# A change to a kernel

A Trainium2 kernel in Tile. Each change is traced through the code before it is run; then its result is given, and at the end why.

## The inputs

The reference program's inputs, by name, type and shape:

~~~text
L0_attn_x: float32 [2, 2048, 256]
L0_attn_w_attn: float32 [256, 768]
L0_attn_w_proj: float32 [256, 256]
L0_attn_lambda_q1: float32 [8]
L0_attn_lambda_q2: float32 [8]
L0_attn_lambda_k1: float32 [8]
L0_attn_lambda_k2: float32 [8]
L0_attn_gamma: float32 [16]
L0_ffn_gate_w: float32 [8, 256]
L0_ffn_beta: float32 [8]
L0_ffn_gate_proj_w: float32 [8, 256, 512]
L0_ffn_up_proj_w: float32 [8, 256, 512]
L0_ffn_down_proj_w: float32 [8, 512, 256]
L0_ffn_shared_gate_w: float32 [1, 256, 512]
L0_ffn_shared_up_w: float32 [1, 256, 512]
L0_ffn_shared_down_w: float32 [1, 512, 256]
L1_attn_in_proj_w: float32 [1024, 256]
L1_attn_conv_w: float32 [512, 1, 4]
L1_attn_conv_b: float32 [512]
L1_attn_x_proj_w: float32 [48, 512]
L1_attn_dt_proj_w: float32 [512, 16]
L1_attn_dt_proj_b: float32 [512]
L1_attn_A_log: float32 [512, 16]
L1_attn_D_skip: float32 [512]
L1_attn_out_proj_w: float32 [256, 512]
L1_ffn_k0: bool [512, 1024]
L1_ffn_k1: bool [1024, 1024]
L1_ffn_k2: bool [1024, 256]
L1_ffn_s0: float32 []
L1_ffn_s1: float32 []
L1_ffn_s2: float32 []
~~~

## The kernel

This version passes the check below.

~~~python
import math
from contextlib import ExitStack
import concourse.bass as bass
import concourse.tile as tile
from concourse import mybir
from concourse.masks import make_identity
from concourse._compat import with_exitstack
F32 = mybir.dt.float32
F32R = mybir.dt.float32r
BF16 = mybir.dt.bfloat16
U8 = mybir.dt.uint8
AF = mybir.ActivationFunctionType
ALU = mybir.AluOpType
AX = mybir.AxisListType
PSUM = bass.MemoryType.PSUM
DRAM = bass.MemoryType.DRAM
P = 128
EPS = 1e-5
LAMBDA_INIT = 0.8 - 0.6 * math.exp(-0.3 * (1 - 1))
MASKED = -(2.0**100)
def new(pool, shape, name, dtype=F32, **kw):
    return pool.tile(shape, dtype, name=name, tag=name, **kw)
def interleave(*sequences):
    order = []
    for k, steps in enumerate(sequences):
        n = len(steps)
        order += [((i + 0.5) / n, k, step) for i, step in enumerate(steps)]
    for _, _, step in sorted(order, key=lambda x: x[:2]):
        step()
@with_exitstack
def block_kernel(ctx: ExitStack, tc: tile.TileContext, t: dict, out: bass.AP):
    nc = tc.nc
    x = t["L0_attn_x"]
    B, S, C = x.shape
    NT = B * S
    NTILE = NT // P
    NBLK = NT // 512
    KC = C // P
    x_t = x.flatten_outer_dims().rearrange("(n p) c -> p n c", p=P)
    out_t = out.flatten_outer_dims().rearrange("(n p) c -> p n c", p=P)
    const = ctx.enter_context(tc.tile_pool(name="const", bufs=1))
    ident = new(const, [P, P], "ident")
    make_identity(nc, ident)
    eps = new(const, [P, 1], "eps")
    nc.gpsimd.memset(eps, EPS)
    accp = ctx.enter_context(tc.tile_pool(name="acc", bufs=1))
    acc = new(accp, [P, NTILE, C], "acc")
    for n in range(NBLK):
        eng = nc.sync if n % 2 == 0 else nc.scalar
        eng.dma_start(acc[:, 4 * n : 4 * n + 4, :], x_t[:, 4 * n : 4 * n + 4, :])
    stat = ctx.enter_context(tc.tile_pool(name="stat", bufs=1))
    mv = new(stat, [P, NTILE, 2], "mv")
    rstd = new(stat, [P, NTILE], "rstd")
    work = ctx.enter_context(tc.tile_pool(name="work", bufs=3))
    def layernorm_stats(n0, n1):
        for n in range(n0, n1):
            st = new(work, [P, nc.vector.BN_STATS_DIM], "bnst")
            nc.vector.bn_stats(st, acc[:, n, :])
            nc.vector.bn_aggr(mv[:, n, :], st)
        nc.scalar.activation(rstd[:, n0:n1], mv[:, n0:n1, 1], AF.Sqrt, bias=eps)
        nc.vector.reciprocal(rstd[:, n0:n1], rstd[:, n0:n1])
    def normalised_transpose(blk, dst, psum_pool, tag):
        xns = []
        for i in range(4):
            n = 4 * blk + i
            xn = new(work, [P, C], "xn", bufs=4)
            nc.vector.tensor_scalar(
                xn, acc[:, n, :], mv[:, n, 0:1], rstd[:, n : n + 1], ALU.subtract, ALU.mult
            )
            xns.append(xn)
        for k in range(KC):
            tp = new(psum_pool, [P, 512], tag)
            for i in range(4):
                nc.tensor.transpose(tp[:, i * P : (i + 1) * P], xns[i][:, k * P : (k + 1) * P], ident)
            if k % 2 == 0:
                nc.scalar.copy(dst[:, k, :], tp)
            else:
                nc.vector.tensor_copy(dst[:, k, :], tp)
    layer0 = ExitStack()
    xp = layer0.enter_context(tc.tile_pool(name="xnT", bufs=1))
    xnT = new(xp, [P, KC, NT], "xnT")
    with tc.tile_pool(name="ps_ln", bufs=4, space=PSUM) as ps:
        step = NTILE // 4
        for q in range(4):
            layernorm_stats(q * step, (q + 1) * step)
            for blk in range(q * step // 4, (q + 1) * step // 4):
                normalised_transpose(blk, xnT[:, :, blk * 512 : (blk + 1) * 512], ps, "tp")
    attention(tc, t, x, acc, xnT, ident, eps)
    w1p = ctx.enter_context(tc.tile_pool(name="w1", bufs=1, side="right"))
    w1 = load_layer1(tc, t, w1p)
    experts(tc, t, acc, xnT)
    layer0.close()
    step = NTILE // 4
    for q in range(4):
        layernorm_stats(q * step, (q + 1) * step)
    layer1(tc, t, B, S, acc, ident, w1, normalised_transpose, out_t)
def attention(tc, t, x, acc, xnT, ident, eps):
    nc = tc.nc
    B, S, C = x.shape
    KC = C // P
    NS = S // P
    NTB = S // 512
    HD = 8
    NG = C // (4 * HD)
    NH = NG * 2
    DV = 2 * HD
    NRING = 11
    R = 4 * HD
    with ExitStack() as ctx:
        wp = ctx.enter_context(tc.tile_pool(name="at_w", bufs=1))
        wqk = new(wp, [P, KC, 2 * C], "wqk")
        wv = new(wp, [P, KC, C], "wv")
        wo = new(wp, [P, KC, C], "wo")
        w_attn = t["L0_attn_w_attn"].rearrange("(k p) e -> p k e", p=P)
        nc.sync.dma_start(wqk, w_attn[:, :, : 2 * C])
        nc.scalar.dma_start(wv, w_attn[:, :, 2 * C :])
        nc.scalar.dma_start(wo, t["L0_attn_w_proj"].rearrange("(k p) e -> p k e", p=P))
        with tc.tile_pool(name="at_wl", bufs=1) as wl:
            gam = new(wl, [P, 1], "gam")
            nc.sync.dma_start(gam, t["gamma_rows"])
            for k in range(KC):
                nc.vector.tensor_scalar(
                    wo[:, k, :], wo[:, k, :], gam, 1.0 - LAMBDA_INIT, ALU.mult, ALU.mult
                )
            lv = new(wl, [P, 4, HD], "lv")
            for i, name in enumerate(("q1", "k1", "q2", "k2")):
                nc.sync.dma_start(lv[:, i, :], t[f"L0_attn_lambda_{name}"].partition_broadcast(P))
            lp = new(wl, [P, 2, HD], "lp")
            nc.vector.tensor_tensor(lp, lv[:, 0::2, :], lv[:, 1::2, :], ALU.mult)
            ls = new(wl, [P, 2], "ls")
            nc.vector.tensor_reduce(ls, lp, AX.X, ALU.add)
            nc.scalar.activation(ls, ls, AF.Exp)
            neglam = new(wp, [P, 1], "neglam")
            nc.vector.tensor_tensor(neglam, ls[:, 1:2], ls[:, 0:1], ALU.subtract)
            nc.vector.tensor_scalar(neglam, neglam, LAMBDA_INIT, None, ALU.subtract)
        identb = new(wp, [P, P], "identb", BF16)
        nc.vector.tensor_copy(identb, ident)
        mask_ts = new(wp, [P, P], "mask_ts", BF16)
        nc.gpsimd.memset(mask_ts, 0.0)
        nc.gpsimd.affine_select(
            out=mask_ts,
            in_=mask_ts,
            compare_op=ALU.is_ge,
            fill=MASKED,
            base=0,
            pattern=[[-1, P]],
            channel_multiplier=1,
        )
        kcs, qsts = [], []
        for i in range(NRING):
            kc = new(wp, [P, 2, 512], f"kc{i}", F32R)
            for r in (R, 64 + R):
                (nc.gpsimd if i % 2 else nc.vector).memset(kc[r : r + 1].bitcast(F32), 1.0)
            kcs.append(kc)
        for i in range(4):
            qsts.append(new(wp, [P, 2, 512], f"qst{i}", F32R))
        dp = ctx.enter_context(tc.tile_pool(name="at_d", bufs=1, space=DRAM))
        sp = ctx.enter_context(tc.tile_pool(name="at_s", bufs=2))
        ps1 = ctx.enter_context(tc.tile_pool(name="at_ps1", bufs=2, space=PSUM))
        ps2 = ctx.enter_context(tc.tile_pool(name="at_ps2", bufs=3, space=PSUM))
        psa = ctx.enter_context(tc.tile_pool(name="at_psa", bufs=1, space=PSUM))
        av = new(psa, [P, 512], "av")
        nc.vector.memset(av, 0.0)
        scratch = {
            (n, b): new(dp, [2 * NH, *dims, S], f"{n}d{b}")
            for n, dims in (("q", (HD, 2)), ("k", (2, HD)))
            for b in range(B)
        }
        def project_qk(b, T):
            cols = slice(b * S + T * 512, b * S + (T + 1) * 512)
            heads = P // HD
            def one(n, e):
                scale = 1.0 / HD if n == "q" else 1.0
                off = C if n == "k" else 0
                pt = new(ps1, [P, 2, 512], "s1")[:, 0]
                for k in range(KC):
                    nc.tensor.matmul(
                        pt,
                        wqk[:, k, off + e * P : off + (e + 1) * P],
                        xnT[:, k, cols],
                        start=(k == 0),
                        stop=(k == KC - 1),
                    )
                parts = new(sp, [P, 2, 512], "parts", F32R)
                nc.scalar.activation(parts[:, 0], pt, AF.Copy, scale=scale)
                nc.vector.scalar_tensor_tensor(
                    parts[:, 1], pt, scale, parts[:, 0].bitcast(F32), ALU.mult, ALU.subtract
                )
                dst = scratch[n, b][e * heads : (e + 1) * heads, :, :, T * 512 : (T + 1) * 512]
                for part in range(2):
                    d = dst[:, :, part] if n == "q" else dst[:, part]
                    nc.sync.dma_start(d, parts[:, part].bitcast(F32))
            return [lambda n=n, e=e: one(n, e) for e in range(KC) for n in "kq"]
        vas = {}
        def project_v(b, T):
            def one(i):
                if i == 0:
                    vas[b, T] = new(sp, [P, 4, NH, DV + 1], "va", bufs=NTB + 1)
                    nc.gpsimd.memset(vas[b, T][:, :, :, DV : DV + 1], 1.0)
                n = b * NS + 4 * T + i
                pt = new(ps1, [P, 2, 512], "s1")[:, 0]
                for k in range(KC):
                    nc.tensor.matmul(
                        pt[:, :C],
                        xnT[:, k, n * P : (n + 1) * P],
                        wv[:, k, :],
                        start=(k == 0),
                        stop=(k == KC - 1),
                    )
                nc.scalar.copy(
                    vas[b, T][:, i, :, 0:DV], pt[:, :C].rearrange("p (h d) -> p h d", d=DV)
                )
            return [lambda i=i: one(i) for i in range(4)]
        def load(grp):
            b, T, g = grp["b"], grp["T"], grp["g"]
            for c in grp["k"] + [grp["q"]]:
                for u, last in users[id(c)]:
                    assert u["at"] >= grp["at"] or u.get("through", -1) >= last
            for j in range(4):
                pair, r = j // 2, 64 * (j % 2)
                kd, qd = scratch["k", b][4 * g + j], scratch["q", b][4 * g + j]
                qd = qd[..., T * 512 : (T + 1) * 512].rearrange("d c n -> (d c) n")
                nc.sync.dma_start(
                    grp["q"][r : r + R, pair].bitcast(F32),
                    qd[None].to_broadcast([2, 2 * HD, 512]),
                )
                kd = kd.rearrange("a d n -> (a d) n")[:, None]
                for ch in range(T + 1):
                    nc.sync.dma_start(
                        grp["k"][ch][r : r + R, pair].bitcast(F32),
                        kd[:, :, ch * 512 : (ch + 1) * 512].to_broadcast([2 * HD, 2, 512]),
                    )
            grp["mpart"] = new(sp, [P, 4, 4, NTB], "mpart")
        def first_pass(grp):
            T = grp["T"]
            def scores(tt, ch, pair):
                last = ch == T
                width = (tt + 1) * P if last else 512
                pt = new(ps1, [P, 2, 512], "s1")
                for i in range(2):
                    r = 64 * i
                    nc.tensor.matmul(
                        pt[:, i, :width],
                        grp["q"][r : r + R, pair, tt * P : (tt + 1) * P],
                        grp["k"][ch][r : r + R, pair, :width],
                        start=True,
                        stop=not last,
                    )
                if last:
                    for i in range(2):
                        nc.tensor.matmul(
                            pt[:, i, tt * P : width], identb, mask_ts, start=False, stop=True
                        )
                nc.vector.tensor_reduce(
                    grp["mpart"][:, tt, 2 * pair : 2 * pair + 2, ch : ch + 1],
                    pt[:, :, :width],
                    AX.X,
                    ALU.max,
                )
            def reduce():
                grp["mneg"] = new(sp, [P, 4, 4], "mneg")
                nc.vector.tensor_reduce(
                    grp["mneg"], grp["mpart"][:, :, :, : T + 1], AX.X, ALU.max, negate=True
                )
            def turn():
                pt = new(ps1, [P, 2, 512], "s1")[:, 0]
                for tt in range(4):
                    nc.tensor.matmul(
                        pt[0:4, tt * P : (tt + 1) * P],
                        grp["mneg"][:, tt, :],
                        ident,
                        start=True,
                        stop=True,
                    )
                mrow = new(sp, [4, 512], "mrow", F32R)
                nc.scalar.copy(mrow, pt[0:4])
                for j in range(4):
                    r = 64 * (j % 2) + R
                    nc.sync.dma_start(
                        grp["q"][r : r + 1, j // 2].bitcast(F32), mrow[j : j + 1].bitcast(F32)
                    )
            steps = [
                lambda tt=tt, ch=ch, pair=pair: scores(tt, ch, pair)
                for ch in range(T + 1)
                for tt in range(4)
                for pair in range(2)
            ]
            return steps + [reduce, turn]
        def second_pass(grp):
            b, T, g = grp["b"], grp["T"], grp["g"]
            nst = 4 * T + 4
            def score(st, j):
                lo = max(0, st - 4 * T) * P
                if (g, st, j) == (0, 0, 0):
                    grp["out"]["ao"] = new(sp, [P, 4, NH, DV], "ao")
                if j == 0:
                    grp[st] = new(sp, [P, 4, 512], "pr")
                pr = grp[st]
                r, pair = 64 * (j % 2), j // 2
                pt = new(ps2, [P, 512], "s2")
                nc.tensor.matmul(
                    pt[:, lo:],
                    grp["k"][st // 4][r : r + R + 1, pair, (st % 4) * P : (st % 4 + 1) * P],
                    grp["q"][r : r + R + 1, pair, lo:],
                    start=True,
                    stop=True,
                )
                nc.scalar.activation(pr[:, j, lo:], pt[:, lo:], AF.Exp)
                if st >= 4 * T:
                    block = pr[:, j, lo : lo + P]
                    nc.gpsimd.affine_select(
                        out=block,
                        in_=block,
                        compare_op=ALU.is_ge,
                        fill=0.0,
                        base=0,
                        pattern=[[1, P]],
                        channel_multiplier=-1,
                    )
            def values(st):
                lo = max(0, st - 4 * T) * P
                pr = grp.pop(st)
                grp["through"] = st
                for j in range(4):
                    nc.tensor.matmul(
                        av[32 * j : 32 * j + DV + 1, lo:],
                        vas[b, st // 4][:, st % 4, 2 * g + j // 2, :],
                        pr[:, j, lo:],
                        start=(st == 0),
                        stop=(st == nst - 1),
                    )
            def copy():
                grp["avs"] = new(sp, [P, 512], "avs")
                nc.scalar.copy(grp["avs"], av)
            def turn():
                pt = new(ps1, [P, 2, 512], "s1")[:, 0]
                for tt in range(4):
                    nc.tensor.transpose(
                        pt[:, tt * P : (tt + 1) * P], grp["avs"][:, tt * P : (tt + 1) * P], ident
                    )
                pt = pt.rearrange("p (t j d) -> p t j d", t=4, j=4)
                r = new(sp, [P, 4, 4, 1], "r")
                nc.vector.reciprocal(r, pt[:, :, :, DV : DV + 1])
                nc.vector.tensor_scalar(r[:, :, 1::2, :], r[:, :, 1::2, :], neglam, None, ALU.mult)
                n = new(sp, [P, 4, 4, DV], "n")
                nc.vector.tensor_tensor(
                    n, pt[:, :, :, 0:DV], r.to_broadcast([P, 4, 4, DV]), ALU.mult
                )
                nc.gpsimd.tensor_tensor(
                    grp["out"]["ao"][:, :, 2 * g : 2 * g + 2, :], n[:, :, 0::2, :], n[:, :, 1::2, :], ALU.add
                )
            return nst, score, values, copy, turn
        def project_out(b, T, out):
            def scale():
                ao = out["ao"]
                sq = new(sp, [P, 4 * NH, DV], "sq", bufs=1)
                a = ao.rearrange("p n h d -> p (n h) d")
                nc.gpsimd.tensor_tensor(sq, a, a, ALU.mult)
                ms = new(sp, [P, 4 * NH], "ms", bufs=1)
                nc.vector.tensor_reduce(ms, sq, AX.X, ALU.add)
                nc.scalar.activation(ms, ms, AF.Sqrt, bias=eps, scale=1.0 / DV)
                nc.vector.reciprocal(ms, ms)
                nc.gpsimd.tensor_tensor(
                    a, a, ms[:, :, None].to_broadcast([P, 4 * NH, DV]), ALU.mult
                )
            oTs = {}
            def turn(i):
                pt = new(ps1, [P, 2, 512], "s1")
                for k in range(KC):
                    nc.tensor.transpose(
                        pt[:, 0, k * P : (k + 1) * P],
                        out["ao"][:, i].rearrange("p h d -> p (h d)")[:, k * P : (k + 1) * P],
                        ident,
                    )
                oTs[i] = new(sp, [P, KC * P], "oT")
                nc.scalar.copy(oTs[i], pt[:, 0, : KC * P])
            def project(i):
                pt = new(ps1, [P, 2, 512], "s1")[:, 0]
                for k in range(KC):
                    nc.tensor.matmul(
                        pt[:, :C],
                        oTs[i][:, k * P : (k + 1) * P],
                        wo[:, k, :],
                        start=(k == 0),
                        stop=(k == KC - 1),
                    )
                n = b * NS + 4 * T + i
                nc.vector.tensor_tensor(acc[:, n, :], acc[:, n, :], pt[:, :C], ALU.add)
            steps = [scale]
            for i in range(4):
                steps += [lambda i=i: turn(i), lambda i=i: project(i)]
            return steps
        LEAD, FETCH = 3, 2
        groups, at = [], 0
        for b in range(B):
            for T in range(NTB):
                for g in range(NG):
                    groups.append(dict(b=b, T=T, g=g, at=at, n=4 * T + 4))
                    at += 4 * T + 4
        users = {}
        beside = []
        def place(begin, end, steps):
            for i, step in enumerate(steps):
                beside.append((begin + (end - begin) * (i + 0.5) / len(steps), len(beside), step))
        ring = 0
        for i, grp in enumerate(groups):
            end = grp["at"] - LEAD
            begin = groups[i - 1]["at"] - LEAD if i else end - grp["n"]
            grp["q"] = qsts[i % 4]
            grp["k"] = [kcs[(ring + c) % NRING] for c in range(grp["T"] + 1)]
            ring += grp["T"] + 1
            for c, tile_ in enumerate(grp["k"]):
                users.setdefault(id(tile_), []).append((grp, 4 * c + 3))
            users.setdefault(id(grp["q"]), []).append((grp, grp["n"] - 1))
            place(begin - FETCH, begin - FETCH, [lambda grp=grp: load(grp)])
            place(begin, end, first_pass(grp))
            if grp["g"] == 0:
                b, T = grp["b"], grp["T"]
                grp["out"] = {}
                before = project_qk(b, T) + project_v(b, T)
                place(begin - FETCH - 2 - 2 * len(before), begin - FETCH - 2, before)
            else:
                grp["out"] = groups[i - 1]["out"]
            if grp["g"] == NG - 1:
                end = grp["at"] + grp["n"]
                place(end + 5, end + 14, project_out(grp["b"], grp["T"], grp["out"]))
        beside.sort(key=lambda x: x[:2])
        def until(time):
            while beside and beside[0][0] <= time:
                beside.pop(0)[2]()
        with tc.manual_schedule(engines={mybir.EngineType.PE}):
            tail = None
            for grp in groups:
                nst, score, values, copy, turn = second_pass(grp)
                for st in range(nst):
                    t0 = grp["at"] + st
                    until(t0)
                    score(st, 0)
                    until(t0 + 0.25)
                    score(st, 1)
                    score(st, 2)
                    if st:
                        values(st - 1)
                    elif tail is not None:
                        tail[0]()
                    if st == 1 and tail is not None:
                        tail[1]()
                        tail = None
                    score(st, 3)
                    until(t0 + 0.75)
                def last(values=values, copy=copy, nst=nst):
                    values(nst - 1)
                    copy()
                tail = last, turn
            tail[0]()
            tail[1]()
            until(math.inf)
def experts(tc, t, acc, xnT):
    nc = tc.nc
    KC, NT = xnT.shape[1], xnT.shape[2]
    NTILE, NBLK = NT // P, NT // 512
    E, C, M = t["L0_ffn_gate_proj_w"].shape
    MC = M // P
    with ExitStack() as ctx:
        rp = ctx.enter_context(tc.tile_pool(name="ex_r", bufs=1))
        wp = ctx.enter_context(tc.tile_pool(name="ex_w", bufs=2))
        hp = ctx.enter_context(tc.tile_pool(name="ex_h", bufs=2))
        ps = ctx.enter_context(tc.tile_pool(name="ex_ps", bufs=2, space=PSUM))
        def load(e):
            if e < E:
                srcs = [t[f"L0_ffn_{n}_proj_w"][e] for n in ("gate", "up", "down")]
            else:
                srcs = [t[f"L0_ffn_shared_{n}_w"][0] for n in ("gate", "up", "down")]
            wg = new(wp, [P, KC, M], "wg")
            wu = new(wp, [P, KC, M], "wu")
            wd = new(wp, [P, MC, C], "wd")
            for w, src in zip((wg, wu, wd), srcs):
                nc.sync.dma_start(w, src.rearrange("(k p) m -> p k m", p=P))
            return wg, wu, wd
        gw = new(rp, [P, KC, E], "gw")
        nc.sync.dma_start(gw, t["gate_wT"].rearrange("(k p) e -> p k e", p=P))
        beta = new(rp, [P, E], "beta")
        nc.sync.dma_start(beta, t["L0_ffn_beta"].partition_broadcast(P))
        loaded = load(0)
        pl = new(ps, [P, NTILE, E], "g")
        for n in range(NTILE):
            for k in range(KC):
                nc.tensor.matmul(
                    pl[:, n, :],
                    xnT[:, k, n * P : (n + 1) * P],
                    gw[:, k, :],
                    start=(k == 0),
                    stop=(k == KC - 1),
                )
        lb = new(rp, [P, NTILE, E], "lb")
        nc.vector.tensor_tensor(lb, pl, beta[:, None, :].to_broadcast([P, NTILE, E]), ALU.add)
        cw = new(rp, [P, NTILE, E], "cw")
        nc.scalar.activation(cw, pl, AF.Sigmoid)
        rank = new(rp, [P, NTILE, E], "rank")
        nc.vector.memset(rank, 0.0)
        for e in range(E):
            before = new(rp, [P, NTILE, E], "before", bufs=2)
            nc.vector.tensor_tensor(
                before[:, :, : e + 1],
                lb[:, :, e : e + 1].to_broadcast([P, NTILE, e + 1]),
                lb[:, :, : e + 1],
                ALU.is_gt,
            )
            if e + 1 < E:
                nc.vector.tensor_tensor(
                    before[:, :, e + 1 :],
                    lb[:, :, e : e + 1].to_broadcast([P, NTILE, E - e - 1]),
                    lb[:, :, e + 1 :],
                    ALU.is_ge,
                )
            nc.vector.tensor_tensor(rank, rank, before, ALU.add)
        nc.vector.scalar_tensor_tensor(cw, rank, 2.0, cw, ALU.is_lt, ALU.mult)
        def up(blk, wg, wu):
            cols = slice(blk * 512, (blk + 1) * 512)
            hT = new(hp, [P, MC, 512], "hT")
            for m in range(MC):
                pg = new(ps, [P, 512], "g")
                pu = new(ps, [P, 512], "u")
                for pt, w in ((pg, wg), (pu, wu)):
                    for k in range(KC):
                        nc.tensor.matmul(
                            pt,
                            w[:, k, m * P : (m + 1) * P],
                            xnT[:, k, cols],
                            start=(k == 0),
                            stop=(k == KC - 1),
                        )
                sg = new(hp, [P, 512], "sg", bufs=3)
                nc.scalar.activation(sg, pg, AF.Silu)
                nc.vector.tensor_tensor(hT[:, m, :], sg, pu, ALU.mult)
            return hT
        def down(e, blk, hT, wd):
            for i in range(4):
                n = 4 * blk + i
                po = new(ps, [P, C], "o", bufs=3)
                for m in range(MC):
                    nc.tensor.matmul(
                        po,
                        hT[:, m, i * P : (i + 1) * P],
                        wd[:, m, :],
                        start=(m == 0),
                        stop=(m == MC - 1),
                    )
                if e < E:
                    nc.vector.scalar_tensor_tensor(
                        acc[:, n, :], po, cw[:, n, e : e + 1], acc[:, n, :], ALU.mult, ALU.add
                    )
                else:
                    nc.vector.tensor_tensor(acc[:, n, :], acc[:, n, :], po, ALU.add)
        behind = None
        for e in range(E + 1):
            wg, wu, wd = loaded
            for blk in range(NBLK):
                hT = up(blk, wg, wu)
                if behind is not None:
                    down(*behind)
                behind = (e, blk, hT, wd)
                if blk == 0 and e < E:
                    loaded = load(e + 1)
        down(*behind)
def load_layer1(tc, t, pool):
    nc = tc.nc
    DI, N = t["L1_attn_A_log"].shape
    C = t["in_projT"].shape[0]
    R = t["dt_projT"].shape[0]
    KC, DC = C // P, DI // P
    F = t["L1_ffn_k1"].shape[0]
    FC = F // P
    w = {}
    w["in"] = new(pool, [P, KC, 2 * DI], "w_in")
    nc.sync.dma_start(w["in"], t["in_projT"].rearrange("(k p) e -> p k e", p=P))
    w["xp"] = new(pool, [P, DC, R + 2 * N], "w_xp")
    nc.sync.dma_start(w["xp"], t["x_projT"].rearrange("(k p) e -> p k e", p=P))
    w["dt"] = new(pool, [R, DI], "w_dt")
    nc.sync.dma_start(w["dt"], t["dt_projT"])
    w["out"] = new(pool, [P, DC, C], "w_out")
    nc.sync.dma_start(w["out"], t["out_projT"].rearrange("(k p) e -> p k e", p=P))
    w["conv"] = new(pool, [P, DC, 4], "w_conv")
    nc.sync.dma_start(w["conv"], t["L1_attn_conv_w"].rearrange("(k p) o j -> p k (o j)", p=P))
    for name, src in (("conv_b", "conv_b"), ("dt_b", "dt_proj_b"), ("D", "D_skip")):
        w[name] = new(pool, [P, DC, 1], f"w_{name}")
        nc.sync.dma_start(w[name], t[f"L1_attn_{src}"].rearrange("(k p o) -> p k o", p=P, o=1))
    w["A"] = new(pool, [P, DC, N], "w_A")
    nc.sync.dma_start(w["A"], t["L1_attn_A_log"].rearrange("(k p) s -> p k s", p=P))
    nc.scalar.activation(w["A"], w["A"], AF.Exp)
    nc.vector.tensor_scalar(w["A"], w["A"], -1.0, None, ALU.mult)
    w["s"] = new(pool, [P, 3], "w_s")
    for i in range(3):
        nc.sync.dma_start(w["s"][:, i : i + 1], t[f"L1_ffn_s{i}"].partition_broadcast(P))
    nc.vector.tensor_scalar(w["s"][:, 0:2], w["s"][:, 0:2], 2.0, None, ALU.mult)
    w["f0"] = new(pool, [P, KC, F], "w_f0")
    w["f1"] = new(pool, [P, FC, F], "w_f1")
    w["f2"] = new(pool, [P, FC, C], "w_f2")
    with tc.tile_pool(name="bits", bufs=2) as bp:
        b0 = new(bp, [P, 2 * KC, F], "b0", U8, bufs=1)
        nc.scalar.dma_start(b0, t["L1_ffn_k0"].rearrange("(k p) f -> p k f", p=P))
        for k in range(KC):
            nc.vector.tensor_tensor(w["f0"][:, k, :], b0[:, k, :], b0[:, KC + k, :], ALU.subtract)
            nc.gpsimd.tensor_scalar(w["f0"][:, k, :], w["f0"][:, k, :], 2.0, 0.0, ALU.mult, ALU.add)
        for name, src in (("f1", "L1_ffn_k1"), ("f2", "L1_ffn_k2")):
            n = w[name].shape[2]
            bits = t[src].rearrange("(k p) f -> p k f", p=P)
            for h in range(0, FC, 4):
                b1 = new(bp, [P, 4, n], f"b{name}", U8)
                nc.scalar.dma_start(b1, bits[:, h : h + 4, :])
                nc.gpsimd.tensor_scalar(
                    w[name][:, h : h + 4, :], b1, 2.0, -1.0, ALU.mult, ALU.add
                )
    return w
def layer1(tc, t, B, S, acc, ident, w, normalised_transpose, out_t):
    nc = tc.nc
    DI, N = t["L1_attn_A_log"].shape
    R = t["dt_projT"].shape[0]
    C = acc.shape[2]
    KC, DC = C // P, DI // P
    F = w["f1"].shape[2]
    FC = F // P
    L = 512
    NSEG = S // L
    with ExitStack() as ctx:
        xp = ctx.enter_context(tc.tile_pool(name="l1_x", bufs=1))
        hp = ctx.enter_context(tc.tile_pool(name="l1_h", bufs=2))
        bp = ctx.enter_context(tc.tile_pool(name="l1_b", bufs=3))
        fp = ctx.enter_context(tc.tile_pool(name="l1_f", bufs=1))
        dp = ctx.enter_context(tc.tile_pool(name="l1_d", bufs=2, space=DRAM))
        psy = ctx.enter_context(tc.tile_pool(name="l1_psy", bufs=1, space=PSUM))
        psf = ctx.enter_context(tc.tile_pool(name="l1_psf", bufs=2, space=PSUM))
        psm = ctx.enter_context(tc.tile_pool(name="l1_psm", bufs=2, space=PSUM))
        def sign_network(seg, xT):
            steps = []
            for half in range(2):
                cols = slice(half * 256, half * 256 + 256)
                h = {}
                def layer(src, dst, wname, nk, m, s, cols=None):
                    if m == 0:
                        h[dst] = new(fp, [P, FC, 256], dst)
                    pt = new(psf, [P, 256], "f")
                    for k in range(nk):
                        rhs = src[:, k, cols] if src is not None else h["h1"][:, k, :]
                        nc.tensor.matmul(
                            pt,
                            w[wname][:, k, m * P : (m + 1) * P],
                            rhs,
                            start=(k == 0),
                            stop=(k == nk - 1),
                        )
                    nc.scalar.activation(h[dst][:, m, :], pt, AF.Relu, scale=w["s"][:, s : s + 1])
                def last(i, half=half):
                    pt = new(psf, [P, 256], "f")
                    for k in range(FC):
                        nc.tensor.matmul(
                            pt,
                            h["h2"][:, k, i * P : (i + 1) * P],
                            w["f2"][:, k, :],
                            start=(k == 0),
                            stop=(k == FC - 1),
                        )
                    n = 4 * seg + 2 * half + i
                    nc.vector.scalar_tensor_tensor(
                        acc[:, n, :], pt, w["s"][:, 2:3], acc[:, n, :], ALU.mult, ALU.add
                    )
                steps += [
                    lambda m=m, c=cols, f=layer: f(xT, "h1", "f0", KC, m, 0, c) for m in range(FC)
                ]
                steps += [lambda m=m, f=layer: f(None, "h2", "f1", FC, m, 1) for m in range(FC)]
                steps += [lambda i=i, f=last: f(i) for i in range(2)]
            return steps
        carry = state = None
        for seg in range(B * NSEG):
            first = seg % NSEG == 0
            xT = new(xp, [P, KC, L], "xT")
            normalised_transpose(seg, xT, psm, "m")
            xc = new(xp, [P, DC, L + 3], "xc")
            if first:
                nc.gpsimd.memset(xc[:, :, 0:3], 0.0)
            else:
                nc.gpsimd.tensor_copy(xc[:, :, 0:3], carry)
            xs = new(xp, [P, DC, L], "xs")
            zs = new(xp, [P, DC, L], "zs")
            for c in range(2 * DC):
                pt = new(psm, [P, L], "m")
                for k in range(KC):
                    nc.tensor.matmul(
                        pt, w["in"][:, k, c * P : (c + 1) * P], xT[:, k, :],
                        start=(k == 0), stop=(k == KC - 1),
                    )
                if c < DC:
                    nc.scalar.copy(xc[:, c, 3:], pt)
                    nc.vector.tensor_scalar(
                        xs[:, c, :], xc[:, c, 0:L], w["conv"][:, c, 0:1], None, ALU.mult
                    )
                    for j in range(1, 4):
                        nc.vector.scalar_tensor_tensor(
                            xs[:, c, :], xc[:, c, j : j + L], w["conv"][:, c, j : j + 1],
                            xs[:, c, :], ALU.mult, ALU.add,
                        )
                    nc.scalar.activation(xs[:, c, :], xs[:, c, :], AF.Silu, bias=w["conv_b"][:, c, :])
                else:
                    nc.scalar.activation(zs[:, c - DC, :], pt, AF.Silu)
            carry = new(bp, [P, DC, 3], "carry")
            nc.gpsimd.tensor_copy(carry, xc[:, :, L:])
            pt = new(psm, [P, L], "m")
            for c in range(DC):
                nc.tensor.matmul(
                    pt[: R + 2 * N, :], w["xp"][:, c, :], xs[:, c, :],
                    start=(c == 0), stop=(c == DC - 1),
                )
            xd = new(xp, [R + 2 * N, L], "xd")
            nc.vector.tensor_copy(xd, pt[: R + 2 * N, :])
            bc = new(dp, [2, N, L], "bc")
            nc.sync.dma_start(bc.rearrange("o s l -> (o s) l"), xd[R:, :])
            dt = new(xp, [P, DC, L], "dt")
            dtx = new(xp, [P, DC, L], "dtx")
            for c0 in range(0, DC, 2):
                e = new(hp, [P, 2, L], "a")
                e1 = new(hp, [P, 2, L], "u")
                lg = new(hp, [P, 2, L], "h")
                for i in range(2):
                    c = c0 + i
                    pt = new(psm, [P, L], "m")
                    nc.tensor.matmul(
                        pt, w["dt"][:, c * P : (c + 1) * P], xd[0:R, :], start=True, stop=True
                    )
                    nc.scalar.activation(e[:, i, :], pt, AF.Abs, bias=w["dt_b"][:, c, :])
                    nc.vector.tensor_scalar(
                        dt[:, c, :], pt, w["dt_b"][:, c, :], 0.0, ALU.add, ALU.max
                    )
                nc.scalar.activation(e, e, AF.Exp, scale=-1.0)
                nc.gpsimd.tensor_scalar(e1, e, 1.0, 1.0, ALU.mult, ALU.add)
                nc.scalar.activation(lg, e1, AF.Ln)
                nc.vector.scalar_tensor_tensor(e1, e1, 1.0, e, ALU.subtract, ALU.subtract)
                d = dt[:, c0 : c0 + 2, :]
                nc.gpsimd.tensor_tensor(d, d, lg, ALU.add)
                nc.gpsimd.tensor_tensor(d, d, e1, ALU.subtract)
                nc.gpsimd.tensor_tensor(dtx[:, c0 : c0 + 2, :], d, xs[:, c0 : c0 + 2, :], ALU.mult)
            old, state = state, new(bp, [P, DC, N], "state", bufs=2)
            py = new(psy, [P, DC, L], "y")
            pending = []
            fill = sign_network(seg, xT)
            filled, total = 0, N * DC // 2
            def accumulate(s, c0, hc):
                for i in range(2):
                    nc.tensor.matmul(
                        py[:, c0 + i, :], ident, hc[:, i, :], start=(s == 0), stop=(s == N - 1)
                    )
            for s in range(N):
                bcs = new(bp, [P, 2, L], "bcs")
                nc.sync.dma_start(bcs, bc[:, s, :].partition_broadcast(P))
                for c0 in range(0, DC, 2):
                    a = new(hp, [P, 2, L], "a")
                    u = new(hp, [P, 2, L], "u")
                    h = new(hp, [P, 2, L], "h")
                    nc.gpsimd.tensor_tensor(
                        u, dtx[:, c0 : c0 + 2, :], bcs[:, 0:1, :].to_broadcast([P, 2, L]), ALU.mult
                    )
                    for i in range(2):
                        c = c0 + i
                        nc.scalar.activation(
                            a[:, i, :], dt[:, c, :], AF.Exp, scale=w["A"][:, c, s : s + 1]
                        )
                        nc.vector.tensor_tensor_scan(
                            h[:, i, :], a[:, i, :], u[:, i, :],
                            0.0 if first else old[:, c, s : s + 1], ALU.mult, ALU.add,
                        )
                    nc.gpsimd.tensor_copy(state[:, c0 : c0 + 2, s : s + 1], h[:, :, L - 1 : L])
                    nc.vector.tensor_tensor(
                        u, h, bcs[:, 1:2, :].to_broadcast([P, 2, L]), ALU.mult
                    )
                    if pending:
                        accumulate(*pending.pop(0))
                    pending.append((s, c0, u))
                    done = s * DC // 2 + c0 // 2 + 1
                    while filled < len(fill) * done // total:
                        fill[filled]()
                        filled += 1
            accumulate(*pending.pop(0))
            y = new(xp, [P, DC, L], "dtx")
            for c in range(DC):
                nc.vector.scalar_tensor_tensor(
                    y[:, c, :], xs[:, c, :], w["D"][:, c, :], py[:, c, :], ALU.mult, ALU.add
                )
                nc.gpsimd.tensor_tensor(y[:, c, :], y[:, c, :], zs[:, c, :], ALU.mult)
            for i in range(4):
                n = 4 * seg + i
                pt = new(psm, [P, L], "m")
                for c in range(DC):
                    nc.tensor.matmul(
                        pt[:, :C], y[:, c, i * P : (i + 1) * P], w["out"][:, c, :],
                        start=(c == 0), stop=(c == DC - 1),
                    )
                nc.vector.tensor_tensor(acc[:, n, :], acc[:, n, :], pt[:, :C], ALU.add)
            nc.sync.dma_start(
                out_t[:, 4 * seg : 4 * seg + 4, :], acc[:, 4 * seg : 4 * seg + 4, :]
            )
_AS_IS = [
    "L0_attn_x", "L0_attn_w_attn", "L0_attn_w_proj", "L0_attn_lambda_q1", "L0_attn_lambda_q2",
    "L0_attn_lambda_k1", "L0_attn_lambda_k2", "L0_ffn_beta", "L0_ffn_gate_proj_w",
    "L0_ffn_up_proj_w", "L0_ffn_down_proj_w", "L0_ffn_shared_gate_w", "L0_ffn_shared_up_w",
    "L0_ffn_shared_down_w", "L1_attn_conv_w", "L1_attn_conv_b", "L1_attn_dt_proj_b",
    "L1_attn_A_log", "L1_attn_D_skip",
]
_TRANSPOSED = {
    "gate_wT": "L0_ffn_gate_w",
    "in_projT": "L1_attn_in_proj_w",
    "x_projT": "L1_attn_x_proj_w",
    "dt_projT": "L1_attn_dt_proj_w",
    "out_projT": "L1_attn_out_proj_w",
}
def kernel(**inputs):
    import numpy as np
    import concourse.bacc as bacc
    from concourse.bass_utils import run_bass_kernel_spmd
    given = {k: np.asarray(v) for k, v in inputs.items()}
    laid = {k: given[k] for k in _AS_IS}
    for k, src in _TRANSPOSED.items():
        laid[k] = given[src].T
    laid["gamma_rows"] = np.tile(given["L0_attn_gamma"], 8).reshape(128, 1)
    for i in range(3):
        laid[f"L1_ffn_k{i}"] = given[f"L1_ffn_k{i}"]
        laid[f"L1_ffn_s{i}"] = given[f"L1_ffn_s{i}"].reshape(1)
    nc = bacc.Bacc("TRN2", target_bir_lowering=False, num_devices=1)
    arrays, args = {}, {}
    for k, a in laid.items():
        a = np.ascontiguousarray(a)
        arrays[f"in_{k}"] = a
        args[k] = nc.dram_tensor(
            f"in_{k}", a.shape, mybir.dt.from_np(a.dtype), kind="ExternalInput"
        ).ap()
    shape = given["L0_attn_x"].shape
    out = nc.dram_tensor("out", shape, F32, kind="ExternalOutput").ap()
    with tile.TileContext(nc) as tc:
        block_kernel(tc, args, out)
    r = run_bass_kernel_spmd(nc, [arrays], core_ids=[0])
    return r.results[0]["out"]
~~~

## The check

Each version is built for the chip and then run in the instruction-level simulator with its race detector on. The run must end, and the outputs must be finite and agree with the reference within bounds. A version can fail by a data race, a semaphore race, a deadlock, NaN or inf, wrong values, a read of memory that it has not written, or a refusal by the build. The simulator fills memory that was never written with NaN and refuses most reads of bytes that still belong to an earlier tile. Tile gives a tile its slot at its first write; tiles of one tag take their slots in the order in which the code first writes them, while other ready work may be reordered; a deadlock over slots is found when the kernel is built.

## Change 1, to the kernel above

~~~diff
--- before.py
+++ after.py
@@ -150,10 +150,13 @@
         for i in range(NRING):
             kc = new(wp, [P, 2, 512], f"kc{i}", F32R)
             for r in (R, 64 + R):
-                (nc.gpsimd if i % 2 else nc.vector).memset(kc[r : r + 1].bitcast(F32), 1.0)
+                (nc.gpsimd if i % 2 else nc.vector).memset(kc[r : r + 2].bitcast(F32), 1.0)
             kcs.append(kc)
         for i in range(4):
-            qsts.append(new(wp, [P, 2, 512], f"qst{i}", F32R))
+            qst = new(wp, [P, 2, 512], f"qst{i}", F32R)
+            for r in (R, 64 + R):
+                nc.gpsimd.memset(qst[r : r + 1].bitcast(F32), 0.0)
+            qsts.append(qst)
         dp = ctx.enter_context(tc.tile_pool(name="at_d", bufs=1, space=DRAM))
         sp = ctx.enter_context(tc.tile_pool(name="at_s", bufs=2))
         ps1 = ctx.enter_context(tc.tile_pool(name="at_ps1", bufs=2, space=PSUM))
@@ -233,24 +236,34 @@
             grp["mpart"] = new(sp, [P, 4, 4, NTB], "mpart")
         def first_pass(grp):
             T = grp["T"]
-            def scores(tt, ch, pair):
+            pts = {}
+            def scores(tt, ch, pair, i):
                 last = ch == T
                 width = (tt + 1) * P if last else 512
-                pt = new(ps1, [P, 2, 512], "s1")
-                for i in range(2):
-                    r = 64 * i
-                    nc.tensor.matmul(
-                        pt[:, i, :width],
-                        grp["q"][r : r + R, pair, tt * P : (tt + 1) * P],
-                        grp["k"][ch][r : r + R, pair, :width],
-                        start=True,
-                        stop=not last,
-                    )
+                if i:
+                    pts[pair] = new(ps1, [P, 2, 512], "s1")
+                pt = pts[pair]
+                r = 64 * i
+                nc.tensor.matmul(
+                    pt[:, i, :width],
+                    grp["q"][r : r + R + 1, pair, tt * P : (tt + 1) * P],
+                    grp["k"][ch][r : r + R + 1, pair, :width],
+                    start=True,
+                    stop=not last,
+                )
+                if i:
+                    return
                 if last:
-                    for i in range(2):
-                        nc.tensor.matmul(
-                            pt[:, i, tt * P : width], identb, mask_ts, start=False, stop=True
-                        )
+                    for turn in range(2):
+                        for half in range(2):
+                            h = slice(64 * half, 64 * half + 64)
+                            nc.tensor.matmul(
+                                pt[:, half ^ turn, tt * P : width],
+                                identb[h],
+                                mask_ts[h],
+                                start=False,
+                                stop=turn == 1,
+                            )
                 nc.vector.tensor_reduce(
                     grp["mpart"][:, tt, 2 * pair : 2 * pair + 2, ch : ch + 1],
                     pt[:, :, :width],
@@ -275,17 +288,18 @@
                 mrow = new(sp, [4, 512], "mrow", F32R)
                 nc.scalar.copy(mrow, pt[0:4])
                 for j in range(4):
-                    r = 64 * (j % 2) + R
+                    r = 64 * (j % 2) + R + 1
                     nc.sync.dma_start(
                         grp["q"][r : r + 1, j // 2].bitcast(F32), mrow[j : j + 1].bitcast(F32)
                     )
             steps = [
-                lambda tt=tt, ch=ch, pair=pair: scores(tt, ch, pair)
+                lambda tt=tt, ch=ch, pair=pair, i=i: scores(tt, ch, pair, i)
                 for ch in range(T + 1)
                 for tt in range(4)
                 for pair in range(2)
+                for i in (1, 0)
             ]
-            return steps + [reduce, turn]
+            return steps, [reduce, turn]
         def second_pass(grp):
             b, T, g = grp["b"], grp["T"], grp["g"]
             nst = 4 * T + 4
@@ -300,8 +314,8 @@
                 pt = new(ps2, [P, 512], "s2")
                 nc.tensor.matmul(
                     pt[:, lo:],
-                    grp["k"][st // 4][r : r + R + 1, pair, (st % 4) * P : (st % 4 + 1) * P],
-                    grp["q"][r : r + R + 1, pair, lo:],
+                    grp["k"][st // 4][r : r + R + 2, pair, (st % 4) * P : (st % 4 + 1) * P],
+                    grp["q"][r : r + R + 2, pair, lo:],
                     start=True,
                     stop=True,
                 )
@@ -401,7 +415,7 @@
         beside = []
         def place(begin, end, steps):
             for i, step in enumerate(steps):
-                beside.append((begin + (end - begin) * (i + 0.5) / len(steps), len(beside), step))
+                beside.append((begin + (end - begin) * i / len(steps), len(beside), step))
         ring = 0
         for i, grp in enumerate(groups):
             end = grp["at"] - LEAD
@@ -413,7 +427,9 @@
                 users.setdefault(id(tile_), []).append((grp, 4 * c + 3))
             users.setdefault(id(grp["q"]), []).append((grp, grp["n"] - 1))
             place(begin - FETCH, begin - FETCH, [lambda grp=grp: load(grp)])
-            place(begin, end, first_pass(grp))
+            steps, turned = first_pass(grp)
+            place(begin, end, steps)
+            place(end - 0.01, end + 0.5, turned)
             if grp["g"] == 0:
                 b, T = grp["b"], grp["T"]
                 grp["out"] = {}
@@ -433,21 +449,17 @@
             for grp in groups:
                 nst, score, values, copy, turn = second_pass(grp)
                 for st in range(nst):
-                    t0 = grp["at"] + st
-                    until(t0)
-                    score(st, 0)
-                    until(t0 + 0.25)
-                    score(st, 1)
-                    score(st, 2)
-                    if st:
-                        values(st - 1)
-                    elif tail is not None:
-                        tail[0]()
-                    if st == 1 and tail is not None:
-                        tail[1]()
-                        tail = None
-                    score(st, 3)
-                    until(t0 + 0.75)
+                    for j in range(4):
+                        until(grp["at"] + st + j / 4 + 0.01)
+                        score(st, j)
+                        if j == 2:
+                            if st:
+                                values(st - 1)
+                            elif tail is not None:
+                                tail[0]()
+                        if (st, j) == (1, 2) and tail is not None:
+                            tail[1]()
+                            tail = None
                 def last(values=values, copy=copy, nst=nst):
                     values(nst - 1)
                     copy()
~~~

### Trace

1. The diff, hunk by hunk.
 - Ring setup: the `kc` memset covers rows `r : r + 2` (32-33 and 96-97). Each `qst` gets rows 32 and 96 set to 0.0 on gpsimd.
 - `scores`: split into one call per `i`, 1 first. `pts[pair]` carries one "s1" tile (two PSUM banks) between the calls. K goes from 32 to 33 rows. The mask matmul becomes four 64-row matmuls over `identb[h]`, `mask_ts[h]`.
 - `turn` of the first pass: `mrow` goes to row R + 1 (33 or 97). `steps` doubles; `reduce` and `turn` are returned separately.
 - `score`: K goes from 33 to 34 rows.
 - `place`: offset `i / len(steps)` instead of `(i + 0.5) / len(steps)`; `turned` is placed at `end - 0.01 .. end + 0.5`.
 - Main loop: one `until` before each `score(st, j)`.

2. Are all the new operand rows written? The first pass reads `r : r + R + 1`, rows 0-32 or 64-96. Rows 0-31 come from `load`. Row 32 of q is the new memset 0.0, over both pairs; row 32 of k is 1.0. The added product is 0 × 1 = 0. The second pass reads 34 rows: row 32 gives 0 and row 33 gives mneg × 1, where k row 33 comes from the widened memset. `load` writes only `r : r + R`, so neither constant is overwritten. The memsets start at partitions 32 and 96. Closed by `memset(kc[r : r + 2]...)` and `memset(qst[r : r + 1]...)`.

3. Is mneg in place before it is read? `turn` is step 1 of 2, at end - 0.01 + 0.51/2 = end + 0.245 = at - 2.755. The second pass starts at `at`. `reduce` at end - 0.01 follows the last `scores`, which stands at end minus one spacing. The spacing is (end - begin)/(16(T+1)): 0.25 normally, 0.125 when T goes from 0 to 1, 0.1875 from 2 to 3, all above 0.01. Group 0 runs entirely at the first `until(0.01)`, in sorted order. Closed.

4. Can the half-open "s1" tile deadlock? `ps1` has two slots. `scores(.., 1)` opens one and `scores(.., 0)` closes it through the `tensor_reduce`. Steps run (1, 0) for pair 0, then (1, 0) for pair 1, and the windows of successive groups meet at `end` without overlapping. At most one tile is therefore half-open. The turn at end + 0.245 falls between the next group's opening at end and its closing at end + 0.25, so it takes the second slot. Its reader is `nc.scalar.copy(mrow, pt[0:4])`, which needs no later PE step. The projections, the tail turn and `project_out` likewise finish their own tile inside one step, so the second slot is released and reused while the first is held. After a batch reset the spacing is 1.0, and several such steps may fall in between, each self-contained. Slots come from a free pool. No cycle appears.

5. Do the moved times break `load`'s assertion or the producers? Load is a single step at begin - FETCH, an integer, run by the j = 0 `until`, the position it had before. `values(st - 1)` still follows `score(st, 2)`, so `through` is the same at that point. `before` ends one step earlier than before, still ahead of load. `project_out` starts at end + 5, while the last group's tail turn runs at st = 1, j = 2, about end + 1.5. The final group uses `until(math.inf)` after the tail. For `vas`, the extra slot of `NTB + 1` and the next batch's T = 1 projection, well after the old batch's last `values`, leave room. Closed.

6. Is the mask value right? With h the lower half, `identb[h].T @ mask_ts[h]` gives mask rows 0-63 and zeros elsewhere; the upper half gives rows 64-127. For bank 0: turn 0 adds half 0 and turn 1 adds half 1 (1 ^ 1 = 0). For bank 1: turn 0 adds half 1, turn 1 adds half 0. Each bank gets the whole mask once. The written bits are set by the score matmul with `start=True` in that bank, and the columns `tt * P : width` lie within `:width`. `stop` is set on the second. The loop variable `turn` is local to `scores`, so the returned `turn` is still the function. Values close.

7. Are the four mask matmuls safe in PSUM? List them by row tile and bank, for T = 0, tt = 0, pair 0, where the tile covers banks b0 (`pt[:, 0]`, 512 fp32 = 2 KiB) and b1:
 - S1: rows 64-96 → b1 (i = 1, the earlier step).
 - S0: rows 0-32 → b0.
 - M1: rows 0-63 → b0 (turn 0, half 0).
 - M2: rows 64-127 → b1 (turn 0, half 1).
 - M3: rows 0-63 → b1 (turn 1, half 0).
 - M4: rows 64-127 → b0 (turn 1, half 1).
 
 M2 and M3 are consecutive, use disjoint row tiles and write the same columns of b1. M1 and M4 do the same in b0, further apart.

8. What orders M2 and M3? Both are TensorE instructions, so Tile gives queue order only; there is no semaphore between them and no instruction of another engine in the chain. The Trainium skill's "TensorE: Matmul & The Clock Gate" states that matmuls on different row groups run concurrently, starts about 4 ns apart. Start and completion order hold, but that does not stop overlap. "PSUM — Partial Sum Buffer" states that different row tiles may not access one bank at the same time, that software must synchronise them, and that the result is a collision error or silently wrong sums.

9. Does the `half ^ turn` order keep them apart in time? All four stream 128 columns, about 53 ns warm. If M1 starts at 0, M2 starts near 4 and ends its stream near 57. M3 shares its row tile with M1 and can start near 53, so it enters b1 while M2 is still writing there. M4 starts near 57, after M1's b0 stream has ended. The rotation thus separates M1 from M4 but leaves M2 and M3 overlapping by a few ns, with nothing enforcing a gap. A middle trip (tt = 2, width 384) has the same 128 mask columns and the same order. The last trip, tt = 3 of any T, is identical.

10. Did the earlier form have the same hazard? There the mask used all 128 rows, which share rows with either score tile, so it could not run beside them in the array. In the second pass each j has its own `ps2` tile, hence its own bank, and a reused bank is first read by the `Exp`. S1 and S0 use separate banks. Only the new mask loop crosses row tiles within a bank.

11. Weighing. Rows, values, slots, times and the assertion close. The remaining fault is the pair M2/M3: two writes from different row tiles into one PSUM bank, ordered only by the queue. It arises at every diagonal chunk of the first pass, beginning with the first group. If the race detector treats row tiles as concurrent, it is met there first, as a PSUM conflict. If it holds queue order sufficient, the arithmetic is right and the version passes. The forecast is a data race, with real doubt about how strictly the simulator models row tiles.

Verdict before the run: it fails with a data race (chance of passing: 42 in 100).

### Result

The version failed with a data race.

~~~text
PsumBankConflict: PSUM bank conflict (core 0): PE WRITE(s1_520) and the earlier PE WRITE(s1_520) both use PSUM bank 3, partitions 0-31, and nothing orders them: the earlier instruction is PE instruction #86 and engine PE is only synchronized with PE instructions through #78. PSUM collision: two Tensor Engine matmuls from different row tiles (stationary operands at SBUF partitions 64 and 0, tiling mode 64x128) write the same PSUM bank quadrant (partitions 0-127 and 0-127) without ordering. The PE array runs different row tiles of one tiling mode concurrently; on trn2 this is NRT error 1004 (PSUM_COLLISION) at 4 or more fp32 columns per matmul and silently wrong sums at 1-2 columns.
Prior Instruction I-524 :  PE Matmult out=[dt.float32@s1_520_set+512:[[1024, 128], [1, 128]]] in=[dt.bfloat16@mask_ts_389_set+8192:[[128, 64], [1, 128]], dt.bfloat16@identb_387_set+8192:[[128, 64], [1, 128]]] start_tensor_calc=False stop_tensor_calc=False tile_size=(64, 128) tile_position=(64, 0) ldweights=False 
Current Instruction I-525 :  PE Matmult out=[dt.float32@s1_520_set+512:[[1024, 128], [1, 128]]] in=[dt.bfloat16@mask_ts_389_set:[[128, 64], [1, 128]], dt.bfloat16@identb_387_set:[[128, 64], [1, 128]]] start_tensor_calc=False stop_tensor_calc=True tile_size=(64, 128) tile_position=(0, 0) ldweights=False 
~~~

## Trying a fix

Steps 7 to 9 already found this. I-524 is M2 (stationary at partition 64, `start=False`, stop False) and I-525 is M3 (partition 0, stop True); both write `pt[:, 1]` of s1_520. PE is synchronized only through #78, not through #86. Each bank's mask needs one matmul over all 128 rows.

~~~diff
--- before.py
+++ after.py
@@ -255,14 +255,8 @@
                     return
                 if last:
-                    for turn in range(2):
-                        for half in range(2):
-                            h = slice(64 * half, 64 * half + 64)
-                            nc.tensor.matmul(
-                                pt[:, half ^ turn, tt * P : width],
-                                identb[h],
-                                mask_ts[h],
-                                start=False,
-                                stop=turn == 1,
-                            )
+                    for bank in range(2):
+                        nc.tensor.matmul(
+                            pt[:, bank, tt * P : width], identb, mask_ts, start=False, stop=True
+                        )
                 nc.vector.tensor_reduce(
                     grp["mpart"][:, tt, 2 * pair : 2 * pair + 2, ch : ch + 1],
~~~

Each bank now gets its score and one full-height mask matmul, the pairing that the passing kernel used. The mask covers every row, so no second row tile adds to the bank. The split score steps, the 33- and 34-row operands and the new timing stay. No tile or memory is added. The remaining risk is a conflict between a 64-row score and the 128-row mask; the trace and the earlier form make this unlikely. Chance of passing: 87 in 100.

The patched version passed the check.

The run confirms that with one mask matmul over all 128 rows per bank the check passes, split score steps and new timing included; the patched version was not run on a chip. The patch cures the fault and gives up the 64-row mask matmuls. "Each bank's mask needs one matmul over all 128 rows" is too strong: both mask halves, copied onto the partitions of that bank's score, would also stay in one row tile.

## Why change 1 failed

The rule is in the message and in the Trainium skill's page "PSUM — Partial Sum Buffer": two row tiles may not write one bank at the same time, and software must order them. Queue order does not.

Before the change each mask matmul held all 128 rows of the array, so it shared rows with either score tile and no other row tile could write beside it.

A chip would be harmed: that page reports error 1004 at four or more fp32 columns, and here there are 128. That harm itself is not run.

The trace in hindsight. The forecast was right and reached by the real cause. Steps 7 and 8 decided it: the list of row tile against bank names M2 and M3, and finds only queue order between them.

Step 11's "The remaining fault is the pair M2/M3" counts too few: M1/M4 in bank b0, and the scores S1/M3 and S0/M4, also cross row tiles within one bank with queue order only in the printed code. Whether the checker would flag those is not run; the patched version has none of these pairs.

Step 9's claim that "The rotation thus separates M1 from M4" rests on a timing estimate. Step 4's "spacing is 1.0" rests on S, which the input list gives as 2048. Its claim that the turn falls between the next group's opening and closing is too general: where T grows by one, the spacing is below 0.245, so that tile is already closed and the next one opens only after the turn.

The first result settles the doubt in step 11: the checker does not accept queue order between writes from two row tiles of one tiling mode into one PSUM bank quadrant. The patched version's pass bears out step 10 on the mask over all rows.

To carry over. When a matmul over all rows is split into row-tile matmuls, list the row tile, tiling mode and PSUM bank of each one, the scores they accumulate onto included, and check that no quadrant (32 partitions) of a bank is written from two row tiles of one tiling mode with only queue order between the writes.
